# A change to a kernel

A Trainium2 kernel in raw Bass. Each change is traced through the code before it is run; then its result is given, and at the end why.

## The inputs

From the reference program:

~~~python
kernel_name = 'mk_adaln_d1_jaxref_r8_e18a4b'
~~~

The reference program's inputs, by name, type and shape:

~~~text
L0_attn_x: float32 [2, 1024, 256]
L0_attn_Wq: float32 [256, 256]
L0_attn_Wk: float32 [256, 256]
L0_attn_Wv: float32 [256, 256]
L0_attn_Wg1: float32 [256, 16]
L0_attn_Wg2: float32 [16, 256]
L0_attn_bg2: float32 [256]
L0_attn_Wgate: float32 [256, 256]
L0_attn_norm_w: float32 [16]
L0_attn_Wo: float32 [256, 256]
L0_ffn_gate_w: float32 [8, 256]
L0_ffn_expert_fc1: float32 [8, 176, 256]
L0_ffn_expert_fc2: float32 [8, 176, 256]
L0_ffn_expert_proj: float32 [8, 256, 176]
L0_ffn_shared_fc1: float32 [704, 256]
L0_ffn_shared_fc2: float32 [704, 256]
L0_ffn_shared_proj: float32 [256, 704]
L0_ffn_shared_gate_w: float32 [1, 256]
L0_c: float32 [2, 256]
L0_wmod: float32 [256, 1536]
~~~

## The kernel

This version passes the check below. Parts that the changes do not touch are left out, as marked.

~~~python
from contextlib import ExitStack
import concourse.bass as bass
from concourse import mybir
F32 = mybir.dt.float32
U32 = mybir.dt.uint32
I32 = mybir.dt.int32
ALU = mybir.AluOpType
ACT = mybir.ActivationFunctionType
AX_X = mybir.AxisListType.X
P = 128
BATCH, SEQ, HID = 2, 1024, 256
HEADS, HEAD = 16, 16
# ... lines 13 to 17 left out
TOK = BATCH * SEQ
KC = HID // P
NTILE = TOK // P
BLK = 512
NBLK = TOK // BLK
BPB = SEQ // BLK
TPB = BLK // P
# ... lines 25 to 139 left out
def adaln_moe(nc, x, cT, wmod, wq, wk, wv, wg1, wg2, bg2, wgate, norm_w, wo,
              router, e_up, e_down, s_up, s_down, out):
    with ExitStack() as ctx:
# ... lines 143 to 146 left out
        def sem(name):
            return ctx.enter_context(nc.semaphore(name))
        xs_dram = nc.dram_tensor("xs_sorted", (XS_ROWS, HX), F32, kind="Internal").ap()
        mod_dram = nc.dram_tensor("mod_rows", (BATCH, 4 * HID), F32, kind="Internal").ap()
# ... lines 151 to 153 left out
        o_ps = [ps("o_even", [P, 512]), ps("o_odd", [P, 512])]
# ... lines 155 to 203 left out
        sq = sb("sq", [P, 2, 512])
        yT = sb("yT", [P, KC, BLK])
        sg = sb("sg", [P, 2, KC, BLK])
        tmp = sb("tmp", [P, 2, HID])
        rows = sb("rows", [P, BATCH, 4, HID])
        GA, SB_, CB1, GB = range(4)
        cols = sb("cols", [P, 2, KC, BATCH])
        csb = sb("csb", [P, KC, BATCH])
        csil = sb("csil", [P, KC, BATCH])
        sgn, mag = tmp[:, 0, :], tmp[:, 1, :]
        csil_b = sg[:, 1, 0, 0:KC * 32].rearrange("p (k b n) -> p k b n", k=KC, b=BATCH)
        yflat = yT[:, :, :].rearrange("p k n -> p (k n)")
# ... lines 216 to 223 left out
        tge = sg[:, 1, 0, 0:ESLOTS * NE].rearrange("p (i e) -> p i e", e=NE)
        tgap = sg[:, 1, 1, 0:ESLOTS * NE].rearrange("p (i e) -> p i e", e=NE)
# ... lines 226 to 244 left out
        iota_f = sb("iota_f", [P, ESLOTS])
        stats = sb("stats", [P, 2, TPB, 6])
        mv = sb("mv", [P, 2, TPB, 2])
        lnv = sb("lnv", [P, 2, TPB])
        rstd = sb("rstd", [P, 2, TPB])
        nmr = sb("nmr", [P, 2, TPB])
        logits = sb("logits", [P, NTILE, NROUT])
        top8 = sb("top8", [P, NTILE, 8])
        top8i = sb("top8i", [P, NTILE, 8], U32)
        topf = sb("topf", [P, TOPK, NTILE])
        sgate_e = sb("sgate_e", [P, NTILE])
        sgate = sb("sgate", [P, NTILE])
        dtop = sb("dtop", [P, NTILE, TOPK])
        psum_p = sb("psum_p", [P, NTILE])
        prec = sb("prec", [P, NTILE])
        pw = sb("pw", [P, NTILE, TOPK])
        resets = sb("resets", [P, BLK])
        rowreset = sb("rowreset", [P, NE, NTH])
        cnt_i = sb("cnt_i", [P, NE], I32)
        ntl_i = sb("ntl_i", [P, NE], I32)
        ntl = sb("ntl", [P, NE])
        tend = sb("tend", [P, NE])
        ebase = sb("ebase", [P, NE])
        gap = sb("gap", [P, NE])
        row_at = sb("row_at", [P, ESLOTS])
        row_u = sb("row_u", [P, ESLOTS], U32)
        end_u = sb("end_u", [P, NE], U32)
        pos = sb("pos", [P, TOPK, NTILE])
        pos_u = sb("pos_u", [P, TOPK, NTILE], U32)
        texp = sb("texp", [P, ESLOTS])
        texp_u = sb("texp_u", [P, ESLOTS], U32)
        texp1 = sb("texp1", [P, ESLOTS])
        tok_i = sb("tok_i", [P, NTILE], I32)
        second = sb("second", [P, XPAIRS, 2])
        turned = sb("turned", [P, XPAIRS, 2, 3])
        goal = sb("goal", [P, XPAIRS, 2, 3])
        goal_u = sb("goal_u", [P, ESLOTS], U32)
        row_step, row_gain = sq[:, 0, 0:HID], sq[:, 1, :].rearrange("p (a n) -> p a n", a=2)
        yout = er_pos[:, :, :].rearrange("p a (t c) -> p a t c", t=2)
        ld_x = [sem(f"ld_x{i}") for i in range(NBLK)]
        ld_c, ld_mod, ld_wg, ld_wgate, ld_wv, ld_wk, ld_wq, ld_wo, ld_rout, ld_sh, ld_ex = (
            sem(n) for n in ("ld_c", "ld_mod", "ld_wg", "ld_wgate", "ld_wv", "ld_wk", "ld_wq",
                             "ld_wo", "ld_rout", "ld_sh", "ld_ex"))
        xs_zero = sem("xs_zero")
        ones_ready = sem("ones_ready")
        const_pool, ident_ready, zero_ready, kv_full = sem("const_pool"), sem("ident_ready"), sem("zero_ready"), sem("kv_full")
        modf_ready, mod_stored, ld_rows = sem("modf_ready"), sem("mod_stored"), sem("ld_rows")
        unit_full, modr_full, nmr_ready, ld_modr = sem("unit_full"), sem("modr_full"), sem("nmr_ready"), sem("ld_modr")
        dve_step, act_step, pool_step = sem("dve_step"), sem("act_step"), sem("pool_step")
        csil_ready, csilb_ready, modc_ready, modr_ready, rows_ready = (
            sem(n) for n in ("csil_ready", "csilb_ready", "modc_ready", "modr_ready", "rows_ready"))
        ln_var, ln_rstd = [sem("ln1_var"), sem("ln2_var")], [sem("ln1_rstd"), sem("ln2_rstd")]
        xn_ready, ht_ready, tt_ready = sem("xn_ready"), sem("ht_ready"), sem("tt_ready")
        zabs_done, zmin_done, zln_done = sem("zabs_done"), sem("zmin_done"), sem("zln_done")
        r_ready, gbase_ready = sem("r_ready"), sem("gbase_ready")
        neg_ready, pos_ready, fac_ready = sem("neg_ready"), sem("pos_ready"), sem("fac_ready")
        sg_ready, v_ready, kh_ready, qeo_ready, qf_ready = (
            sem(n) for n in ("sg_ready", "v_ready", "kh_ready", "qeo_ready", "qf_ready"))
        ktok_ready, kvin_ready, state_ready, decay_ready, tst_ready = (
# ... lines 304 to 311 stand in the diff
        silu_done, hs_ready, shev_done = sem("silu_done"), sem("hs_ready"), sem("shev_done")
        picked_ready, rank_full, rank_read, dlog_ready, pexp_ready, posu_ready, texp_ready = (
            sem(n) for n in ("picked_ready", "rank_full", "rank_read", "dlog_ready", "pexp_ready", "posu_ready",
                             "texp_ready"))
        xs_ready, ld_xt, xt_full, xT_ready, up_full, esilu_done, h_ready = (
            sem("xs_ready"), [sem(f"ld_xt{i}") for i in range(XPAIRS)], sem("xt_full"), sem("xT_ready"),
            sem("up_full"), sem("esilu_done"), sem("h_ready"))
        hTp_full, hTe_ready, down_full, y_out, ys_stored = (
            sem("hTp_full"), sem("hTe_ready"), sem("down_full"), sem("y_out"), [sem(f"ys_st{i}") for i in range(4)])
        weights_ready, row_ready, end_ready = sem("weights_ready"), sem("row_ready"), sem("end_ready")
        gain_ready, sdn_scaled = sem("gain_ready"), sem("sdn_scaled")
        rt_ready = sem("rt_ready")
        goal_ready, texp1_ready, odd_ready = sem("goal_ready"), sem("texp1_ready"), sem("odd_ready")
        ld_y = [sem(f"ld_y{i}") for i in range(NBLK)]
        comb_done, out_stored = sem("comb_done"), [sem(f"out_stored{i}") for i in range(TPB)]
        def v_rows(s, t):
            return vpad_odd[:, t] if t < 2 and s % 2 else vpad[:, t]
        def released(key):
            kind, blk, j = key
            return {
                "MODC": [(modc_ready, 2)],
                "XT": [(ht_ready, 2 * blk + j + 1)],
                "LR": [(tt_ready, blk + 1)],
                "Z": [(zabs_done, 2 * blk + j + 1), (zmin_done, 2 * blk + j + 1)],
                "G": [(sg_ready, 2 * blk + j + 1)],
                "V": [(v_ready, 2 * blk + j + 1)],
                "K": [(kh_ready, 2 * blk + j + 1)],
                "WO": [(woev_done, 2 * blk + j + 1)],
                "Q": [(qeo_ready, 4 * blk + 2 * j + 2)],
                "KT": [(ktok_ready, 2 * blk + j + 1)],
                "HT": [(h2T_ready, 2 * blk + j + 1)],
                "RT": [(rt_ready, blk + 1)],
                "RX": [(logit_ready, blk + 1)],
                "RK": [(rank_read, 2)],
                "SA": [(silu_done, FTS * blk + j + 1)] if j < FTS - 1 else [(hs_ready, FTS * blk + j + 1)],
                "SB": [(hs_ready, FTS * blk + j + 1)],
                "SD": [(shev_done, 2 * blk + j + 1)],
            }[kind]
        def bank(key):
            return (work + at_ps[2:] + at_ps[:2])[BANK_OF[key]]
        def wait_unit(eng, key):
            eng.wait_ge(unit_full, TURN[key] + 1)
        class Steps:
            def __init__(self, eng, s):
                self.eng, self.s, self.n = eng, s, 0
            def did(self, ins):
                self.n += 1
                ins.then_inc(self.s, 1)
                return self.n
            def sync(self):
                self.eng.wait_ge(self.s, self.n)
        block = ctx.enter_context(nc.Block())
        @block.sync
        def _(sp):
            sp.dma_start(x_sb[:, 0:TPB, :], x[0:BLK, :].rearrange("(t p) c -> p t c", p=P)).then_inc(ld_x[0], 16)
            sp.dma_start(csb[:, :, :], cT).then_inc(ld_c, 16)
            sp.dma_start(wmod_sb[:, :, 0:2 * HID], wmod.rearrange("(k p) n -> p k n", p=P)[:, :, 0:2 * HID]
                         ).then_inc(ld_mod, 16)
            sp.wait_ge(zero_ready, 4)
# ... lines 371 to 399 left out
            for b in range(BATCH):
                for w, made in enumerate((mod_gain, mod_raw, mod_raw, mod_gain)):
                    p0 = 32 * w + 16 * b
                    sp.dma_start(mod_dram[b:b + 1, w * HID:(w + 1) * HID], made[p0:p0 + 1, :]).then_inc(mod_stored, 16)
            sp.wait_ge(mod_stored, 16 * 4 * BATCH)
            for b in range(BATCH):
                sp.dma_start(rows[:, b, :, :].rearrange("p w n -> p (w n)"),
                             mod_dram[b:b + 1, :].broadcast_to([P, 4 * HID])).then_inc(ld_rows, 16)
            sp.wait_ge(set_used, 2 * NBLK)
# ... lines 409 to 452 left out
        @block.gpsimd
        def _(pool):
            g = nc.gpsimd
            steps = Steps(pool, pool_step)
            g.memset(ones[:, :], 1.0).then_inc(ones_ready, 1)
            g.memset(wg1_sb[:, :, :], 0.0).then_inc(zero_ready, 1)
            g.memset(wg2_sb[:, :], 0.0).then_inc(zero_ready, 1)
            g.memset(rout_sb[:, :, :], 0.0).then_inc(zero_ready, 1)
            steps.did(g.memset(lr_bias[:, :], 0.0))
            g.memset(eps_c[:, :], EPS).then_inc(zero_ready, 1)
            steps.did(g.memset(ident[:, :], 0.0))
            steps.sync()
            g.affine_select(out=ident[:, :], in_=ident[:, :], compare_op=ALU.not_equal, fill=1.0,
                            base=0, pattern=[[-1, P]], channel_multiplier=1).then_inc(ident_ready, 1)
            for m in (tri, bd16, causal):
                steps.did(g.memset(m[:, :] if m is not causal else m[:, :, :], 1.0 if m is not bd16 else 1.0 / HEAD))
            steps.did(g.memset(rowreset[:, :, :], 1.0))
            steps.did(g.memset(esil[:, :, FE:ODD0], 0.0))
            steps.did(g.memset(resets[:, :], 1.0))
            steps.sync()
            steps.did(g.affine_select(out=tri[:, :], in_=tri[:, :], compare_op=ALU.is_gt, fill=0.0,
                                      base=0, pattern=[[1, P]], channel_multiplier=-1))
            bd_v = bd16[:, :].rearrange("p (h v) -> p h v", v=HEAD)
            steps.did(g.affine_select(out=bd_v, in_=bd_v, compare_op=ALU.is_ge, fill=0.0,
                                      base=0, pattern=[[-HEAD, P // HEAD], [0, HEAD]], channel_multiplier=1))
            steps.sync()
            steps.did(g.affine_select(out=bd_v, in_=bd_v, compare_op=ALU.is_ge, fill=0.0,
                                      base=HEAD - 1, pattern=[[HEAD, P // HEAD], [0, HEAD]], channel_multiplier=-1))
            for e in range(2):
                half = causal[CHUNK * e:CHUNK * (e + 1), :, :]
                steps.sync()
                steps.did(g.affine_select(out=half, in_=half, compare_op=ALU.is_ge, fill=0.0,
                                          base=0, pattern=[[0, 2 * NPAIR], [1, CHUNK]], channel_multiplier=-1))
            for j in range(0, NPAIR, 2):
                steps.sync()
                steps.did(g.affine_select(out=lr_bias[:, :], in_=lr_bias[:, :], compare_op=ALU.not_equal, fill=1.0,
                                          base=-(32 * j + LOWR), pattern=[[0, 1]], channel_multiplier=1))
            steps.sync()
            steps.did(g.memset(rowreset[:, :, 0:1], 0.0))
            steps.did(g.memset(resets[:, :].rearrange("p (c l) -> p c l", l=CHUNK)[:, :, 0:1], 0.0))
            steps.did(g.iota(iota_i[:, :], [[1, ESLOTS]], base=0, channel_multiplier=0))
            steps.did(g.iota(tok_i[:, :], [[P, NTILE]], base=-NOWHERE, channel_multiplier=1))
            steps.sync()
            steps.did(g.tensor_copy(h2tok[:, :, X_TOK], tok_i[:, :]))
            steps.did(g.memset(h2tok[:, :, X_TURN], float(TOK)))
            steps.did(g.memset(h2tok[:, :, X_NONE], 0.0))
            for b in range(BATCH):
                steps.did(g.memset(h2tok[:, b * (NTILE // BATCH):(b + 1) * (NTILE // BATCH), X_BATCH], float(b)))
            steps.sync()
            for j in range(NPAIR):
                q = slice(32 * j, 32 * j + 32)
                steps.did(g.tensor_scalar(pmask[q, :], bd16[q, 32 * j:32 * j + 32], float(HEAD), None, ALU.mult))
                steps.sync()
            g.tensor_scalar(qsel[:, :], pmask[:, :].rearrange("p (h v) -> p h v", v=HEAD)[:, :, 0], SCALE, None,
                            ALU.mult).then_inc(const_pool, 1)
            steps.did(g.memset(vpad_odd, 0.0))
            steps.sync()
            g.memset(vpad, 0.0).then_inc(zero_ready, 1)
# ... lines 511 to 535 stand in the diff
                    k = steps.did(g.tensor_tensor(f_all[:, :, :], f_base[:, :, :], f_last[:, :, :], ALU.mult))
                    steps.sync()
                    for gr in range(KC):
                        g.tensor_copy(decay[:, gr, :, 1:CPB],
                                      f_all[:, gr, 1:CPB].unsqueeze(1).broadcast_to([P, 32, CPB - 1])).then_inc(decay_ready, 1)
                    steps.did(g.tensor_tensor(
                        tmask[:, :, :, :], f_base[:, :, :].unsqueeze(3).broadcast_to([P, KC, CPB, 32]),
                        free_dims(pmask[:, :], [[0, KC], [0, CPB], [1, 32]]), ALU.mult))
                    steps.sync()
                    pool.wait_ge(state_ready, s + 1)
                    first = 1 if s % BPB == 0 else 0
                    ins = g.tensor_tensor(
                        tst[:, :, 1:CPB, :], state[:, s % 2, :, :, 0:CPB - 1].rearrange("p g v c -> p g c v"),
                        tmask[:, :, 1:CPB, :], ALU.mult)
                    if not first:
                        steps.did(ins)
                        steps.sync()
                        ins = g.tensor_tensor(tst[:, :, 0, :], state[:, 1 - s % 2, :, :, CPB - 1],
                                              tmask[:, :, 0, :], ALU.mult)
                    ins.then_inc(tst_ready, 1)
                    pool.wait_ge(tst_ready, s + 1)
            g.memset(zero_row, 0.0).then_inc(zero_ready, 1)
            for hf in range(2):
                pool.wait_ge(posu_ready, hf + 1)
                pool.wait_ge(weights_ready, hf + 1)
                pool.wait_ge(h2tok_ready, NBLK // 2 * (hf + 1))
                for n in range(TOPK * NTH):
                    k, t = n // NTH, hf * NTH + n % NTH
                    sent = hf * TOPK * NTH + n
                    if sent and sent % TRAIN == 0:
                        pool.wait_ge(xs_ready, 16 * sent)
                    g.indirect_dma_start(out=xs_dram, out_offset=bass.IndirectOffsetOnAxis(ap=pos_u[:, k, t:t + 1], axis=0),
                                         in_=h2tok[:, t, :], in_offset=None).then_inc(xs_ready, 16)
            pool.wait_ge(texp1_ready, 1)
            def goals(q):
                slot = q % XPAIRS
                pool.wait_ge(ld_xt[slot], 32 * (q // XPAIRS + 1))
                if q >= XPAIRS:
                    pool.wait_ge(y_out, 2 * (q - XPAIRS) + 2)
                for u in range(2):
                    steps.did(g.tensor_scalar(second[:, slot, u:u + 1], xt[:, slot, u, X_EXP:X_EXP + 1],
                                              texp1[:, 2 * q + u:2 * q + u + 1], None, ALU.is_equal))
                steps.sync()
                steps.did(g.tensor_tensor(turned[:, slot, :, :], xt[:, slot, :, X_TURN:X_NONE + 1],
                                          second[:, slot, :].unsqueeze(2).broadcast_to([P, 2, 3]), ALU.mult))
                steps.sync()
                g.tensor_tensor(goal[:, slot, :, :], turned[:, slot, :, :], xt[:, slot, :, X_TOK:X_BATCH + 1],
                                ALU.add).then_inc(goal_ready, 2)
                pool.wait_ge(goal_ready, 2 * q + 2)
                steps.did(g.tensor_scalar(goal_u[:, 2 * q:2 * q + 2], goal[:, slot, :, 0], float(NOWHERE), None, ALU.add))
                steps.sync()
            def put_rows(q):
                for u in range(min(2, ETILES - 2 * q)):
                    i = 2 * q + u
                    pool.wait_ge(y_out, i + 1)
                    g.indirect_dma_start(out=ys_dram, out_offset=bass.IndirectOffsetOnAxis(ap=goal_u[:, i:i + 1], axis=0),
                                         in_=yout[:, q % 2, u, :], in_offset=None, bounds_check=TOPK * TOK - 1,
                                         oob_is_err=False).then_inc(ys_stored[i % 4], 16)
            goals(0)
# ... lines 595 to 614 left out
        def _(act):
# ... lines 616 to 631 left out
            def evac_mod_rows():
                act.wait_ge(modr_full, 1)
                a.activation(mod_raw, o_ps[0][:, 0:HID], ACT.Copy).then_inc(modr_ready, 1)
# ... lines 635 to 671 left out
                wait_unit(act, ("LR", s, 0))
                if s == 0:
                    act.wait_ge(const_pool, 1)
                a.activation(tT[:, :], bank(("LR", s, 0))[:, :], ACT.Identity,
                             bias=lr_bias[:, 0:1]).then_inc(tt_ready, 1)
            def z_abs(s):
                for gr in range(KC):
                    wait_unit(act, ("Z", s, gr))
                    a.activation(za[:, gr, :], bank(("Z", s, gr))[:, :], ACT.Abs).then_inc(zabs_done, 1)
            def softplus(s):
                act.wait_ge(zabs_done, 2 * s + 2)
                steps.did(a.activation(za[:, :, :], za[:, :, :], ACT.Exp, scale=-1.0))
                steps.sync()
                a.activation(za[:, :, :], za[:, :, :], ACT.Ln, bias=1.0).then_inc(zln_done, 1)
            def gate_neg(s, gr):
                act.wait_ge(r_ready, 2 * s + gr + 1)
                if s >= 1 and gr == 0:
                    act.wait_ge(qeo_ready, 4 * s)
                a.activation(er_neg[:, gr, :], gk[:, gr, :], ACT.Exp, scale=-1.0 / GATE_NORM).then_inc(neg_ready, 1)
            def gate_exps(s):
                for gr in range(KC):
                    a.activation(er_pos[:, gr, :], gk[:, gr, :], ACT.Exp, scale=1.0 / GATE_NORM).then_inc(pos_ready, 1)
                if s >= 1:
                    act.wait_ge(tst_ready, s)
                    act.wait_ge(state_ready, s)
                a.activation(f_base[:, :, :], gbase[:, :, :], ACT.Exp, scale=1.0 / GATE_NORM).then_inc(fac_ready, 1)
                a.activation(f_last[:, :, :], gk[:, :, :].rearrange("p g (c l) -> p g c l", c=CPB)[:, :, :, CHUNK - 1],
                             ACT.Exp, scale=1.0 / GATE_NORM).then_inc(fac_ready, 1)
            def out_squares(b):
                act.wait_ge(set_used, 2 * b + 2)
                for e in range(2):
                    if b >= 1:
                        act.wait_ge(y_ready, 2 * b)
                    a.activation(sq[:, e, :], o_ps[e][:, :], ACT.Square).then_inc(sq_ready, 1)
            def out_rms(b):
                for e in range(2):
                    act.wait_ge(ms_full, 2 * b + e + 1)
                    a.activation(sq[:, e, :], at_ps[e][:, :], ACT.Ln, bias=eps_c[:, 0:1]).then_inc(mln_done, 1)
                for e in range(2):
                    act.wait_ge(mln_done, 2 * b + e + 1)
                    a.activation(sq[:, e, :], sq[:, e, :], ACT.Exp, scale=-0.5).then_inc(rms_ready, 1)
            def weight_exps(hf):
                tl = slice(hf * NTH, (hf + 1) * NTH)
                act.wait_ge(dlog_ready, 2 * hf + 2)
                steps.did(a.activation(dlog[hf], dlog[hf], ACT.Exp))
                steps.did(a.activation(pw[:, tl, :], dtop[:, tl, :], ACT.Exp))
                steps.sync()
                a.activation(dtop[:, tl, :], dtop[:, tl, :], ACT.Copy).then_inc(pexp_ready, 1)
            act.wait_ge(modc_ready, 2)
            evac_xT(0)
            evac_low_rank(0)
            z_abs(0)
            for s in range(NBLK + 1):
                b, h = s - 1, s - 2
                if s < NBLK:
                    softplus(s)
                else:
                    rstd_of(1, h + 1, h)
# ... lines 730 to 736 stand in the diff
                fill(s, "gates")
                fills = [place for place in ("half", "second") if FILL.get((s, place))]
                if not fills:
                    exp_ln_tables()
                if s < NBLK:
                    if h >= 0:
                        rstd_of(1, h + 1, h)
                    if b < 0:
                        act.wait_ge(zero_ready, 5)
                    evac_v(s, 0)
                    gate_neg(s, 0)
                    gate_neg(s, 1)
                    if b >= 0:
                        out_squares(b)
                    if h >= 0:
                        evac_h2T(h, (0,))
                    gate_exps(s)
                else:
                    fill(s, "half")
                    evac_h2T(h)
                    fill(s, "second")
                    out_squares(b)
                    evac_router(h)
                if fills:
                    exp_ln_tables()
                if s + 1 < NBLK:
                    rstd_of(0, s + 2, 0)
                if h >= 0 and s < NBLK:
                    evac_h2T(h, (1,))
                if b >= 0:
                    out_rms(b)
                if h >= 0 and s < NBLK:
                    evac_router(h)
                if s + 1 < NBLK:
                    x_rows(s + 1)
                if h >= 0:
                    sgate_exp(h)
                if s == NBLK:
                    weight_exps(0)
                if FILL.get((s, "norm")):
                    silu_tables()
                    fill(s, "norm")
                if s < NBLK:
                    if s == 0:
                        evac_mod_rows()
                    evac_v(s, 1)
                    for gr in range(KC):
                        wait_unit(act, ("KT", s, gr))
                        a.activation(ktok[:, :, gr, :], bank(("KT", s, gr))[:, :].rearrange("p (t c) -> p t c", t=TPB),
                                     ACT.Copy).then_inc(ktok_ready, 1)
                if s + 1 < NBLK:
                    evac_xT(s + 1)
                    evac_low_rank(s + 1)
                    z_abs(s + 1)
            fill(NBLK, "stats")
            exp_ln_tables()
            rstd_of(1, NBLK, NBLK - 1)
            silu_tables()
# ... lines 795 to 919 left out
        def _(dve):
# ... lines 921 to 945 left out
            v.tensor_copy(csil_b[:, :, :, :], csil[:, :, :].unsqueeze(3).broadcast_to([P, KC, BATCH, 16])).then_inc(csilb_ready, 1)
# ... lines 947 to 949 left out
            modc = bank(("MODC", 0, 0))[:, 0:4 * BATCH].rearrange("p (w k b) -> p w k b", w=2, k=KC)
# ... lines 951 to 982 left out
            def scale_sdn():
                wait_unit(dve, ("SD", NBLK - 2, 1))
                steps.sync()
                v.tensor_tensor(sdn_sb[:, :, :], sdn_sb[:, :, :],
                                rows[:, BATCH - 1, GB, :].unsqueeze(1).broadcast_to([P, FTS, HID]),
# ... lines 988 to 1013 left out
                    scale_sdn()
            def fill(s, place, part=slice(None)):
                for kind, blk, i in FILL.get((s, place), ())[part]:
                    if kind == "U":
                        mult_up(blk, i)
                    else:
                        add_down(blk, 0)
                        add_down(blk, 1)
            def evac_logits(b):
                tl = slice(b * TPB, (b + 1) * TPB)
                wait_unit(dve, ("RX", b, 0))
                v.tensor_copy(logits[:, tl, :], bank(("RX", b, 0))[:, 0:P].rearrange("p (t e) -> p t e", t=TPB)[:, :, 0:NROUT]
                              ).then_inc(logit_ready, 1)
            def top_two(b):
                dve.wait_ge(logit_ready, b + 1)
                for t in range(b * TPB, (b + 1) * TPB):
                    steps.did(v.max(top8[:, t, :], logits[:, t, 0:NE]))
                steps.sync()
                for t in range(b * TPB, (b + 1) * TPB):
                    steps.did(v.max_index(top8i[:, t, :], top8[:, t, :], logits[:, t, 0:NE]))
            def sgate_of(b):
                tl = slice(b * TPB, (b + 1) * TPB)
                dve.wait_ge(sge_ready, b + 1)
                steps.did(v.tensor_scalar(sgate[:, tl], sgate_e[:, tl], 1.0, None, ALU.add))
                steps.sync()
                steps.did(v.reciprocal(sgate[:, tl], sgate[:, tl]))
                steps.sync()
            def z_min(s):
                if s >= 1:
                    dve.wait_ge(pos_ready, 2 * s)
                    dve.wait_ge(fac_ready, 2 * s)
                for gr in range(KC):
                    wait_unit(dve, ("Z", s, gr))
                    dve.wait_ge(zabs_done, 2 * s + gr + 1)
                    v.tensor_scalar(gk[:, gr, :], bank(("Z", s, gr))[:, :], 0.0, None, ALU.min).then_inc(zmin_done, 1)
            def log_gate(s, gr):
                dve.wait_ge(zln_done, s + 1)
                dve.wait_ge(zmin_done, 2 * s + gr + 1)
                steps.did(v.tensor_tensor(gk[:, gr, :], gk[:, gr, :], za[:, gr, :], ALU.subtract))
                steps.sync()
                starts = gk[:, gr, :].rearrange("p (c l) -> p c l", c=CPB)[:, :, 0]
                v.tensor_copy(gbase[:, gr, :], starts).then_inc(gbase_ready, 1)
                dve.wait_ge(gbase_ready, 2 * s + gr + 1)
                steps.did(v.memset(starts, 0.0))
                steps.sync()
                v.tensor_tensor_scan(gk[:, gr, :], resets[:, :], gk[:, gr, :], 0.0,
                                     ALU.mult, ALU.add).then_inc(r_ready, 1)
            def mask_scores(n):
                if n >= 2:
                    dve.wait_ge(set_used, n - 1)
                for j in MASK_ORDER:
                    dve.wait_ge(at_full, NPAIR * n + j + 1)
                    v.copy_predicated(atm[:, n % 2, j, :], causal[:, :, :].bitcast(U32).rearrange("p r l -> p (r l)"),
                                      at_ps[j][:, :]).then_inc(atm_ready, 1)
            def h2_rows(b):
                ln_rows(1, b + 1, xn2, b * TPB, None)
                steps.sync()
                ht = h2tok[:, b * TPB:(b + 1) * TPB, 0:HID]
                bc = [rows[:, b // BPB, w, :].unsqueeze(1).broadcast_to([P, TPB, HID]) for w in (CB1, SB_)]
# ... lines 1073 to 1086 stand in the diff
                steps.sync()
                ga2 = rows[:, b // BPB, GA, :].unsqueeze(1).broadcast_to([P, 2, HID])
                v.tensor_tensor(tmp[:, :, :], bank(("WO", b, jj))[:, :].rearrange("p (t c) -> p t c", t=2), ga2,
                                ALU.mult).then_inc(woev_done, 1)
                dve.wait_ge(woev_done, 2 * b + jj + 1)
                xv = x_sb[:, b * TPB + 2 * jj:b * TPB + 2 * jj + 2, :]
                steps.did(v.tensor_tensor(xv, xv, tmp[:, :, :], ALU.add))
                steps.sync()
            def next_state(s):
                dve.wait_ge(fac_ready, 2 * s + 2)
                if s >= 1:
                    steps.sync()
                kv_v = kv_in[:, :, :, :].rearrange("p g v (t h) -> p g t h v", h=2)
                for e in range(2):
                    dve.wait_ge(kv_full, 2 * s + e + 1)
                    fl = f_last[:, :, :].rearrange("p g (t h) -> p g t h", h=2)[:, :, :, e]
                    v.tensor_tensor(kv_v[:, :, :, e, :], at_ps[e][:, 0:256].rearrange("p (g t v) -> p g t v", g=KC, t=TPB),
                                    fl.unsqueeze(3).broadcast_to([P, KC, TPB, 32]), ALU.mult).then_inc(kvin_ready, 1)
                dve.wait_ge(kvin_ready, 2 * s + 2)
                dve.wait_ge(decay_ready, 2 * s + 2)
                if s % BPB:
                    steps.did(v.tensor_tensor(carry[:, :, :], state[:, 1 - s % 2, :, :, CPB - 1],
                                              f_all[:, :, 0:1].broadcast_to([P, KC, 32]), ALU.mult))
                    steps.sync()
                    steps.did(v.tensor_tensor(kv_in[:, :, :, 0], kv_in[:, :, :, 0], carry[:, :, :], ALU.add))
                    steps.sync()
                if s >= 1:
                    dve.wait_ge(tst_ready, s)
                v.tensor_tensor_scan(state[:, s % 2, :, :, :].rearrange("p g v c -> p (g v c)"),
                                     decay[:, :, :, :].rearrange("p g v c -> p (g v c)"),
                                     kv_in[:, :, :, :].rearrange("p g v c -> p (g v c)"), 0.0,
                                     ALU.mult, ALU.add).then_inc(state_ready, 1)
            dve.wait_ge(const_pool, 1)
            z_min(0)
            for s in range(NBLK + 1):
                b, h = s - 1, s - 2
                if h >= 0:
                    ln_stats(1, h * TPB)
                if s < NBLK:
                    log_gate(s, 0)
                if b >= 0:
                    if s == 1:
                        dve.wait_ge(zero_ready, 6)
                    mask_scores(2 * b)
                fill(s, "gates")
                if h >= 0:
                    h2_rows(h)
                fill(s, "half")
                if b >= 0:
                    mask_scores(2 * b + 1)
                if s == NBLK:
                    steps.did(v.tensor_copy(iota_f[:, :], iota_i[:, :]))
                    steps.sync()
                    steps.did(v.tensor_scalar(ebase[:, :], iota_f[:, 0:NE], float(ESTRIDE), None, ALU.mult))
                    pick_experts(dve, v, steps, 0)
                fill(s, "second")
                if s < NBLK:
                    log_gate(s, 1)
                if h >= 0 and s == NBLK:
                    evac_logits(h)
                    top_two(h)
                    wait_unit(dve, ("RK", 0, 0))
                    copy_ranks(dve, v, 0, bank(("RK", 0, 0)))
                if s == NBLK:
                    positions(dve, v, steps, 0)
                    token_weights(dve, v, steps, 0)
                if s + 1 < NBLK:
                    dve.wait_ge(ld_x[s + 1], 16)
                    ln_stats(0, (s + 1) * TPB)
                if s < NBLK:
                    for gr in range(KC):
# ... lines 1158 to 1163 stand in the diff
                    v.scalar_tensor_tensor(out=nmr[:, 0, :], in0=mv[:, 0, :, 0], scalar=-1.0, in1=rstd[:, 0, :],
                                           op0=ALU.mult, op1=ALU.mult).then_inc(nmr_ready, 1)
                if s < NBLK:
                    for gr in range(KC):
                        wait_unit(dve, ("Q", s, gr))
                        dve.wait_ge(pos_ready, 2 * s + gr + 1)
                        for h_ in range(2):
                            v.scalar_tensor_tensor(
# ... lines 1172 to 1184 stand in the diff
                    add_out(b, 0)
                else:
                    finish_mod_rows()
                if s < NBLK:
                    next_state(s)
                if s + 1 < NBLK:
                    z_min(s + 1)
                if b >= 0:
                    add_out(b, 1)
                else:
                    scale_wo()
            ln_stats(1, (NBLK - 1) * TPB)
            fill(NBLK, "stats")
            h2_rows(NBLK - 1)
            fill(NBLK, "ln")
            fill(NBLK, "transposed")
            evac_logits(NBLK - 1)
            top_two(NBLK - 1)
            sgate_of(NBLK - 1)
            pick_experts(dve, v, steps, 1)
            token_weights(dve, v, steps, 1)
            dve.wait_ge(rank_full, 1)
            copy_ranks(dve, v, 1, at_ps[1])
            positions(dve, v, steps, 1)
            tile_tables(dve, v, steps)
            fill(NBLK, "top2")
            fill(NBLK, "scatter")
            def expert_h(i, u):
                dve.wait_ge(esilu_done, i + 1)
                v.tensor_tensor(hidden(u), at_ps[2 + u % 2][:, FE:2 * FE], hidden(u), ALU.mult).then_inc(h_ready, 1)
            def evac_hT(q, w):
                dve.wait_ge(hTp_full, q + 1)
                v.tensor_copy(hTe[:, w % 2, :], o_ps[w % 2][:, 0:3 * P]).then_inc(hTe_ready, 1)
            def row_gains(i, u):
                if not isinstance(i, int) or i:
                    dve.wait_ge(y_out, i)
                dve.wait_ge(goal_ready, i + 2)
                for t in range(2):
                    v.scalar_tensor_tensor(out=row_gain[:, t, :], in0=row_step, scalar=goal[:, (u // 2) % XPAIRS, t, 2:3],
                                           in1=rows[:, 0, GB, :], op0=ALU.mult, op1=ALU.add).then_inc(gain_ready, 1)
            def evac_y(i0, q0, u):
                dve.wait_ge(down_full, q0 + u // 2 + 1)
                dve.wait_ge(gain_ready, i0 + u + 2 - u % 2)
                v.scalar_tensor_tensor(out=yout[:, (u // 2) % 2, u % 2, :], in0=work[u % 2][:, 0:HID],
                                       scalar=goal[:, (u // 2) % XPAIRS, u % 2, 1:2], in1=row_gain[:, u % 2, :],
                                       op0=ALU.mult, op1=ALU.mult).then_inc(y_out, 1)
            def y_slot_free(i0, u):
                n = 16 * (u // 4)
                if not isinstance(i0, int) or i0 or n:
                    dve.wait_ge(ys_stored[u % 4], i0 * 4 + n)
            def group(i0, q0, tiles=EGRP, first=False):
                for u in range(0, tiles, 2):
                    expert_h(i0 + u, u)
                    if u or not first:
                        evac_hT(q0 + u // 2 - 1, (u // 2 - 1) % XPAIRS)
                        row_gains(i0 + u - 2 if u else i0 - 2, (u - 2) % EGRP)
                    if u + 1 < tiles:
                        expert_h(i0 + u + 1, u + 1)
                    for t in range(2):
# ... lines 1244 to 1249 left out
            dve.wait_ge(y_ready, 2 * NBLK)
# ... lines 1251 to 1326 left out
        def _(pe):
# ... lines 1328 to 1342 left out
            def mod_cols():
# ... lines 1344 to 1346 left out
                for w in range(2):
                    for h in range(KC):
                        for k in range(KC):
                            c0 = w * HID + h * P
                            ins = t_.matmul(o[:, (w * KC + h) * BATCH:(w * KC + h + 1) * BATCH], wmod_sb[:, k, c0:c0 + P],
                                            csil[:, k, :], start=(k == 0), stop=(k == KC - 1))
                ins.then_inc(unit_full, 1)
            def mod_rows():
                pe.wait_ge(csilb_ready, 1)
                pe.wait_ge(ld_modr, 16)
                for k in range(KC):
                    for w in range(4):
                        ins = t_.matmul(o_ps[0][32 * w:32 * w + 32, 0:HID], csil_b[:, k, :, :].rearrange("p b n -> p (b n)"),
# ... lines 1360 to 1391 left out
            def from_state(b):
                opened = [False, False]
                for t in range(TPB):
                    for gr in range(KC):
                        for e in range(2):
                            c = 2 * t + e
                            if c > 0 or b % BPB > 0:
                                for j in range(NPAIR):
                                    r = slice(32 * j, 32 * j + 32)
                                    t_.matmul(o_ps[e][r, o_reg(gr, t)], tst[r, gr, c, :],
# ... lines 1402 to 1404 left out
            def from_chunk(b, n):
                pe.wait_ge(atm_ready, NPAIR * (n + 1))
                for tl in range(2):
                    t = 2 * (n % 2) + tl
                    for gr in range(KC):
                        for h in range(2):
                            q = (tl * KC + gr) * P + h * CHUNK
                            for e in range(2):
                                ks = slice(CHUNK * e, CHUNK * (e + 1))
                                for j in range(NPAIR):
                                    ins = t_.matmul(o_ps[e][32 * j:32 * j + 32, o_reg(gr, t)],
# ... lines 1416 to 1418 left out
                ins.then_inc(set_used, 1)
# ... lines 1420 to 1480 left out
            def mean_squares(b):
                for e in range(2):
                    pe.wait_ge(sq_ready, 2 * b + e + 1)
                    t_.matmul(at_ps[e][:, :], bd16[:, :], sq[:, e, :], start=True, stop=True).then_inc(ms_full, 1)
# ... lines 1485 to 1491 left out
            def project_out(b, jj):
                if b == 0:
                    pe.wait_ge(rows_ready, 1)
                pe.wait_ge(y_ready, 2 * b + 2)
                o = begin(("WO", b, jj))
                for t in range(2):
                    tk = slice((2 * jj + t) * P, (2 * jj + t + 1) * P)
                    for k in range(KC):
                        ins = t_.matmul(o[:, t * HID:(t + 1) * HID], yT[:, k, tk], wo_sb[:, k, :],
                                        start=(k == 0), stop=(k == KC - 1))
                ins.then_inc(unit_full, 1)
            def key_values(s, e):
                if e == 0:
                    pe.wait_ge(ktok_ready, 2 * s + 2)
                    pe.wait_ge(v_ready, 2 * s + 2)
                    if s >= 1:
                        pe.wait_ge(mln_done, 2 * s)
# ... lines 1509 to 1530 left out
            for s in range(NBLK + 1):
# ... lines 1532 to 1545 left out
                if b >= 0:
                    pe.wait_ge(qf_ready, 2 * b + 2)
                    pe.wait_ge(tst_ready, b + 1)
                    if b >= 1:
                        pe.wait_ge(y_ready, 2 * b)
# ... lines 1551 to 1643 left out
            def hid_T(i, q, w, tiles=2):
                pe.wait_ge(h_ready, i + tiles)
                at_least(pe, hTe_ready, q, -1)
                o, hid = o_ps[w % 2], esil[:, w % 2, :]
# ... lines 1648 to 1702 left out
            pe.wait_ge(mln_done, 2 * NBLK)
# ... lines 1704 to 1721 left out
def kernel(**inputs):
# ... lines 1723 to 1726 left out
    arrays = {
        "x": v["L0_attn_x"].reshape(TOK, HID),
        "cT": v["L0_c"].reshape(BATCH, KC, P).transpose(2, 1, 0),
# ... lines 1730 to 1748 left out
    return r.results[0]["out_rows"].reshape(BATCH, SEQ, HID)
~~~

## The check

Each version is built for the chip and then run in the instruction-level simulator with its race detector on. The run must end, and the outputs must be finite and agree with the reference within bounds. A version can fail by a data race, a semaphore race, a deadlock, NaN or inf, wrong values, a read of memory that it has not written, or a refusal by the build. The simulator fills memory that was never written with NaN and refuses most reads of bytes that still belong to an earlier tile. The race detector takes semaphore waits and drains, with what follows from them, as order. Queue order serves between TensorE's matmuls and transposes, except in the row-tile case below; on another engine it does not order a compute instruction's write after an earlier compute instruction's read, whatever the distance. It also counts as data races, when nothing orders them, two engines on one PSUM bank and 32-partition quadrant, reads included; two matmuls from different row tiles of one tiling mode into one bank and quadrant; and two Pool instructions in which different Q7 cores both read or both write the same 16 partitions, the cores being counted from each operand's start partition. A wait on an engine's compute instruction covers its earlier compute instructions. Most reads of SBUF or PSUM bytes last written under another tensor's name are refused, padding included.

## Change 1, to the kernel above

~~~diff
--- before.py
+++ after.py
@@ -304,8 +304,8 @@
             sem(n) for n in ("ktok_ready", "kvin_ready", "state_ready", "decay_ready", "tst_ready"))
         at_full, atm_ready, set_used = (sem(n) for n in ("at_full", "atm_ready", "set_used"))
         ms_full = sem("ms_full")
-        sq_ready, mln_done, rms_ready, m_ready, y_ready = (
-            sem(n) for n in ("sq_ready", "mln_done", "rms_ready", "m_ready", "y_ready"))
+        sq_ready, mln_done, rms_ready, og_ready, y_ready = (
+            sem(n) for n in ("sq_ready", "mln_done", "rms_ready", "og_ready", "y_ready"))
         woev_done, x1_ready, h2tok_ready, h2T_ready = (
             sem(n) for n in ("woev_done", "x1_ready", "h2tok_ready", "h2T_ready"))
         logit_ready, sge_ready, sgate_ready = sem("logit_ready"), sem("sge_ready"), sem("sgate_ready")
@@ -511,25 +511,14 @@
             g.memset(atm, 0.0).then_inc(zero_ready, 1)
             steps.did(g.memset(decay[:, :, :, :], 0.0))
             steps.sync()
-            def tokens_of_chunks(ap, e):
-                return ap.rearrange("p g (t h l) -> p g t h l", t=TPB, h=2)[:, :, :, e, :]
             for s in range(NBLK + 1):
                 def whole_queries(gr):
                     pool.wait_ge(qeo_ready, 4 * s + 2 * gr + 2)
                     g.tensor_tensor(qf[:, gr, :].rearrange("p (c l) -> p c l", c=CPB), qeo[:, gr, :, 0, :],
                                     qeo[:, gr, :, 1, :], ALU.add).then_inc(qf_ready, 1)
                 if s < NBLK:
-                    whole_queries(0)
-                if s >= 1:
-                    b = s - 1
-                    for e in range(2):
-                        pool.wait_ge(rms_ready, 2 * b + e + 1)
-                        if e == 0:
-                            pool.wait_ge(sg_ready, 2 * b + 2)
-                        m = sq[:, e, :].rearrange("p (g t l) -> p g t l", g=KC, t=TPB)
-                        g.tensor_tensor(m, m, tokens_of_chunks(sg[:, b % 2, :, :], e), ALU.mult).then_inc(m_ready, 1)
-                if s < NBLK:
-                    whole_queries(1)
+                    for gr in range(KC):
+                        whole_queries(gr)
                     pool.wait_ge(fac_ready, 2 * s + 2)
                     if s >= 1:
                         pool.wait_ge(state_ready, s)
@@ -730,7 +719,7 @@
                 silu_tables()
                 if s < NBLK:
                     if s >= 2:
-                        act.wait_ge(m_ready, 2 * (s - 1))
+                        act.wait_ge(og_ready, 2 * (s - 1))
                     for gr in range(KC):
                         wait_unit(act, ("G", s, gr))
                         a.activation(sg[:, s % 2, gr, :], bank(("G", s, gr))[:, :], ACT.Silu).then_inc(sg_ready, 1)
@@ -1073,14 +1062,25 @@
                 steps.did(v.tensor_tensor(xn2[:, :, :], xn2[:, :, :], bc[0], ALU.mult))
                 steps.sync()
                 v.tensor_tensor(ht, xn2[:, :, :], bc[1], ALU.add).then_inc(h2tok_ready, 1)
+            def tokens_of_chunks(ap, e):
+                return ap.rearrange("p g (t h l) -> p g t h l", t=TPB, h=2)[:, :, :, e, :]
+            def y_half(e):
+                return tokens_of_chunks(yT[:, :, :], e)
             def gated_out(b):
+                if b == 0:
+                    dve.wait_ge(mod_stored, 16 * 4 * BATCH)
+                dve.wait_ge(set_used, 2 * b + 2)
+                dve.wait_ge(sg_ready, 2 * b + 2)
+                for e in range(2):
+                    v.tensor_tensor(y_half(e), o_ps[e][:, :].rearrange("p (g t l) -> p g t l", g=KC, t=TPB),
+                                    tokens_of_chunks(sg[:, b % 2, :, :], e), ALU.mult).then_inc(og_ready, 1)
+            def normed_out(b):
                 if b == 0:
                     dve.wait_ge(ld_rows, 16 * BATCH)
                 for e in range(2):
-                    dve.wait_ge(m_ready, 2 * b + e + 1)
-                    ov = o_ps[e][:, :].rearrange("p (g t l) -> p g t l", g=KC, t=TPB)
-                    yv = yT[:, :, :].rearrange("p g (t h l) -> p g t h l", t=TPB, h=2)[:, :, :, e, :]
-                    v.tensor_tensor(yv, ov, sq[:, e, :].rearrange("p (g t l) -> p g t l", g=KC, t=TPB),
+                    dve.wait_ge(og_ready, 2 * b + e + 1)
+                    dve.wait_ge(rms_ready, 2 * b + e + 1)
+                    v.tensor_tensor(y_half(e), y_half(e), sq[:, e, :].rearrange("p (g t l) -> p g t l", g=KC, t=TPB),
                                     ALU.mult).then_inc(y_ready, 1)
             def add_out(b, jj):
                 wait_unit(dve, ("WO", b, jj))
@@ -1158,6 +1158,8 @@
                         wait_unit(dve, ("K", s, gr))
                         dve.wait_ge(neg_ready, 2 * s + gr + 1)
                         v.tensor_tensor(kh[:, gr, :], bank(("K", s, gr))[:, :], er_neg[:, gr, :], ALU.mult).then_inc(kh_ready, 1)
+                if b >= 0:
+                    gated_out(b)
                 fill(s, "norm", slice(0, -1))
                 if s + 1 < NBLK:
                     dve.wait_ge(ln_rstd[0], s + 2)
@@ -1172,13 +1174,12 @@
                                 out=qeo[:, gr, :, h_, :], in0=bank(("Q", s, gr))[:, :].rearrange("p (c l) -> p c l", c=CPB),
                                 scalar=qsel[:, h_:h_ + 1], in1=er_pos[:, gr, :].rearrange("p (c l) -> p c l", c=CPB),
                                 op0=ALU.mult, op1=ALU.mult).then_inc(qeo_ready, 1)
-                if h >= 0 and s < NBLK:
-                    evac_logits(h)
                 if s == NBLK:
                     sgate_of(h)
                 if b >= 0:
-                    gated_out(b)
+                    normed_out(b)
                     if h >= 0 and s < NBLK:
+                        evac_logits(h)
                         top_two(h)
                         sgate_of(h)
                     fill(s, "norm", slice(-1, None))
~~~

### Trace

1. The hunks, in order.
- Semaphores: `m_ready` becomes `og_ready`.
- Pool loop: the multiply of `sq` by `sg` goes, with its waits on `rms_ready` and `sg_ready`. The two `whole_queries` calls become adjacent.
- ACT silu: the wait before `sg[:, s % 2]` is rewritten moves to `og_ready`.
- DVE functions: `gated_out(b)` now reads `o_ps[e]` and `sg` and writes `yT`. The new `normed_out(b)` multiplies `yT` by `sq` in place.
- DVE loop: `gated_out(b)` is called straight after the `kh` loop.
- DVE loop: `evac_logits(h)` moves behind `normed_out(b)`.

2. The semaphore. `og_ready` gets one increment per `e`, both from DVE. Block 0 gives 1 and 2, block 3 gives 7 and 8. `normed_out` waits for `2 * b + e + 1`, so 1 and 2 first, 7 and 8 last. ACT at s=2 waits for 2, which covers both reads of `sg[:, 0]` for b=0 before the overwrite. At s=3 it waits for 4, covering `sg[:, 1]` for b=1. One engine makes the increments, so no count can be met by a stranger.

3. Pool's removed waits. Does the `tst` rewrite lose its protection against `from_state(b)` still reading? For s=1, Pool still runs `pool.wait_ge(state_ready, s + 1)`, value 2. DVE's second state scan follows `kv_full`, and PE's `key_values(1, 0)` waits for `mln_done` 2. ACT's Ln follows `ms_full`, the squares and `set_used` 2. PE's reads of `tst` for b=0 are therefore complete before the write. The same chain holds at s=3, with `mln_done` 6. At s=4 Pool has no loop work and goes to `g.memset(zero_row, 0.0)` sooner than before. The lines that place `zero_row` are left out.

4. `whole_queries(1)` is earlier. It waits for `qeo_ready` 4s+4, the same kind of wait that guards `whole_queries(0)` at 4s+2. Both rest on the Q units coming after PE's earlier readers of `qf`. PE's order there is left out, but half 0 already wrote its part of `qf` without a wait on the squares.

5. Who else holds `yT` when `gated_out` writes it? For b=1, `project_out(0, 0)` and `project_out(0, 1)` read `yT`. DVE ended the previous trip with `add_out(0, 1)`, whose `wait_unit(dve, ("WO", b, jj))` covers both PE projections. For b=3 it is `add_out(2, 1)`. For b=0, SP reads `mod_gain` and `mod_raw`, possibly views of `yflat`. The new wait is `mod_stored` at 16*4*2 = 128, exactly eight DMAs of 16. The full count means all eight are done, which closes that reader.

6. Legality and perf of the new multiply. It has one PSUM input, `o_ps[e]`, and one SBUF input, `sg`, with fp32 output to SBUF. The Trainium skill's page on PSUM allows VectorE at most one tensor input from PSUM, which is kept. Both views have shape [128, 2, 4, 64], so shapes agree. `normed_out` has two SBUF inputs starting at partition 0. The in-place read of `yT` is ordered by DVE's own wait on `og_ready`.

7. `o_ps` against TensorE. `gated_out(b)` waits for `set_used` 2b+2, so block b's sums are finished. PE for block b waits for `y_ready` 2b before reopening the banks. `y_ready` now comes from `normed_out(b - 1)`, which follows `gated_out(b - 1)` on DVE and waits for its `og_ready`. The overwrite is ordered. ACT's rewrite of `sq` also waits for `y_ready` 2b, so the reads of `sq` are closed.

8. `o_ps` against ScalarE. ACT's `out_squares(b)` does `act.wait_ge(set_used, 2 * b + 2)` and then `a.activation(sq[:, e, :], o_ps[e][:, :], ACT.Square)`. For b=0 both it and `gated_out(0)` await `set_used` 2. They read the same banks, `o_even` and `o_odd`, all four quadrants. The Trainium skill's page on PSUM says ScalarE read against VectorE read on one bank and quadrant collides, and the check counts reads too. In the old text DVE came behind `m_ready`, which came behind `rms_ready`, hence after the squares. That chain is gone.

9. Does any other DVE wait cover the squares before `gated_out`? Trip s=1, b=0:
- `sg_ready` 2 was reached in trip s=0, long before the squares.
- `mod_stored` 128 comes from SP and depends on `evac_mod_rows` in trip 0.
- `neg_ready` 3 and 4 come from `gate_neg(1, 0)` and `gate_neg(1, 1)`. ACT issues both before `out_squares(0)`, so they prove nothing about it.
- `zln_done` 2 and `ld_x[2]` are earlier or unrelated.
- `fac_ready` and `pos_ready` for s=1, from `gate_exps` after the squares, are awaited only later, in the Q loop, `next_state` and `z_min(2)`.
- `rms_ready` is awaited only in `normed_out`.

10. One indirect path remains: `wait_unit(dve, ("K", s, gr))`. It would cover the squares only if PE issued `mean_squares(b)`, with its wait on `sq_ready`, ahead of the K units. PE's loop body is left out. No printed line shows that order, and the K projections need nothing from the squares. The middle trip s=2, b=1 has the same picture: `set_used` 4 releases both engines, and `neg_ready` 5 and 6 precede the squares. In the reverse direction ACT has no wait on block b's `og_ready` counts before `out_squares(b)`, so nothing orders DVE's read first either.

11. The last trip, s=4, b=3, has no K wait. `token_weights(dve, v, steps, 0)` may wait for `pexp_ready`, which ACT gives after `out_rms(3)`, but its body is left out. That could cover only this trip, not s=1 to 3.

12. The moved `evac_logits(h)`. Could holding the RX bank longer form a cycle? `normed_out(b)` needs `rms_ready`, and ACT issues `out_rms(b)` before `evac_router(h)`. The RX unit follows `rt_ready`, so PE's mean squares are already done. `top_two(h)` still follows `evac_logits(h)`. No cycle appears.

13. Weighing: counts, the `yT` reuse, `sg` reuse and the Pool reordering close. The unordered pair is ACT's Square and DVE's multiply on `o_ps[0]` and `o_ps[1]`, both released by the same `set_used` value, in trips 1 to 3. Only an unseen PE order could close it. The forecast is a data race by PSUM bank conflict.

Verdict before the run: it fails with a data race (chance of passing: 17 in 100).

### Result

The version failed with a data race.

~~~text
PsumBankConflict: PSUM bank conflict (core 0): DVE READ(o_even) and the earlier Activation READ(o_even) both use PSUM bank 6, partitions 0-31, and nothing orders them: the earlier instruction is Activation instruction #45 and engine DVE is only synchronized with Activation instructions through #44.
Prior Instruction I-1063 : ACT Activation wait:S[set_used]>=2 out=[dt.float32@sq_set:[[1024, 128], [1, 512]]] in=[dt.float32@o_even_set:[[512, 128], [1, 512]], 0, 1, 0] func=ActivationFunctionType.Square  update:S[sq_ready]++1
Current Instruction I-1809 : DVE TensorTensor wait:S[sg_ready]>=2 out=[dt.float32@yT_set:[[1024, 128], [128, 8], [1, 64]]] in=[dt.float32@o_even_set:[[512, 128], [1, 512]], dt.float32@sg_set:[[2048, 128], [128, 8], [1, 64]]] op=AluOpType.mult  update:S[og_ready]++1
~~~

## Trying a fix

Step 8 found this fault. Activation's Square on `o_even`, I-1063, awaits `set_used` 2, and DVE's multiply I-1809 reads bank 6 too. DVE is synchronized only through Activation #44, one short of #45. Each multiply needs its own square's `sq_ready`, at `2 * b + e + 1`.

~~~diff
--- before.py
+++ after.py
@@ -1073,4 +1073,5 @@
                 dve.wait_ge(sg_ready, 2 * b + 2)
                 for e in range(2):
+                    dve.wait_ge(sq_ready, 2 * b + e + 1)
                     v.tensor_tensor(y_half(e), o_ps[e][:, :].rearrange("p (g t l) -> p g t l", g=KC, t=TPB),
                                     tokens_of_chunks(sg[:, b % 2, :, :], e), ALU.mult).then_inc(og_ready, 1)
~~~

The squares give `sq_ready` 1 and 2 for block 0, 7 and 8 for block 3, so each DVE read of `o_ps[e]` follows its square. ACT needs `y_ready` only from the previous trip and the masks and gates that DVE issues before `gated_out`, so no cycle appears. The main remaining risk is Pool's earlier `g.memset(zero_row, 0.0)`, whose placement is not printed and which formerly followed `rms_ready` 8. A pass is likely. Chance of passing: 82 in 100.

The patched version passed the check.

The run confirms that the per-half `sq_ready` waits remove the race, with no cycle. The `zero_row` risk, a guess at left-out lines, did not show in it. The patch cures the fault, though the version was not run on a chip. The change stays whole; only the overlap of the two reads of one bank is given up, since half 1's Square may still run beside half 0's multiply. The wait on `set_used` stays, now redundant.

## Why change 1 failed

The deciding rule is in the check and in the Trainium skill's page on PSUM: two engines may not use one bank and quadrant at once, reads included. Before the change, DVE reached `o_ps` only behind `m_ready`, which Pool raised after `rms_ready`, hence after the Square. A chip would be harmed where the two reads overlap: by that page, colliding readers mostly get wrong data and the run completes with status 1004.

The trace in hindsight. Step 8 decided it, and step 9 supplied the search of DVE's other waits. Trips 1 to 3 were blamed; the message shows the pair of trip 1.

The failing run settles step 10's doubt for that trip: the K wait did not cover the Square. For trips 2 and 3, and for the last trip, the message shows nothing. Steps 10 and 11 rested on left-out lines, as did the ends of steps 3 and 4 and the `yflat` view in step 5.

The patched version passed with the moved `evac_logits(h)` and Pool's earlier work in place, which agrees with steps 4 and 12 and brought out no fault at `zero_row`.

Recounted: 8 DMAs of 16 give 128, and `og_ready` runs from 1 to 8. The deciding steps 8 and 9 hold.

To carry over. When a PSUM access moves to another engine or to another place in its queue, check that it is ordered, before or after, against every other engine's access to that bank and quadrant, reads included. If two readers on different engines wait only on the matmuls that filled the bank, nothing orders the readers against each other.
